# A change to a kernel

A Trainium2 kernel in raw Bass. Each change is traced through the code before it is run; then its result is given, and at the end why.

## The inputs

The reference program's inputs, by name, type and shape:

~~~text
x: float32 [3125, 32]
src: int32 [53125]
dst: int32 [53125]
edge_type_86: int32 [53125]
edge_weight: float32 [53125]
L0_gnn_weight: float32 [16, 32, 32]
L0_gnn_w_comp: float32 [86, 16]
L0_gnn_self_loop_weight: float32 [32, 32]
L0_gnn_A1_w: float32 [32, 32]
L0_gnn_A1_b: float32 [32]
L0_gnn_A2_w: float32 [32, 32]
L0_gnn_A2_b: float32 [32]
L0_gnn_rel_emb: float32 [86, 32]
~~~

## The kernel

This version passes the check below. Parts that the changes do not touch are left out, as marked.

~~~python
from collections import namedtuple
from contextlib import ExitStack
import numpy as np
import concourse.bass as bass
import concourse.mybir as mybir
from concourse.alu_op_type import AluOpType as ALU
F32 = mybir.dt.float32
BF16 = mybir.dt.bfloat16
I32 = mybir.dt.int32
U32 = mybir.dt.uint32
ACT = mybir.ActivationFunctionType
AX = mybir.AxisListType.X
P = 128
D = 32
NB = 16
EPS = 1e-5
SLOTS = 25
PARTS = (8, 7, 10)
WIDE = max(PARTS)
LEFT = PARTS[0] + PARTS[1]
BANKS = (slice(0, LEFT), slice(LEFT, SLOTS))
GC = 4
KT = NB * D // P
BPT = P // D
KEY = 4096
RECIP, SHIFT = 5243, 17
LW = D + 2
MW = WIDE * LW
TERMS = 3
SRCW = P + D
TABW = 3 * D
There = namedtuple("There", "ahead new turn weigh spread count")
def graph_kernel(nc, x, src, dst, etype, weight, bases, w_comp, self_w, a1_w, a1_b, a2_w, a2_b, rel_emb, out):
    N, E, R = x.shape[0], src.shape[0], w_comp.shape[0]
    ROWS = N // SLOTS
    PAD = N
    assert N == ROWS * SLOTS and ROWS < P
    CH = -(-E // (P * GC)) * GC
    GROUPS = CH // GC
    NBLK = 4
    BR = CH // NBLK
    FULL = E // P
    TAIL = E - FULL * P
    LASTROWS = FULL - (NBLK - 1) * BR
    assert CH == BR * NBLK and LASTROWS == BR - 1 and GROUPS % 4 == 0
    NT = -(-SLOTS // 4)
    TAB_CUTS = (0, 3, 5, NT)
    PIECES = len(TAB_CUTS) - 1
    SQ = 5
    QS = SLOTS // SQ
    src_tab = nc.dram_tensor("src_tab", [P * SLOTS, SRCW], F32).ap()
    dst_tab = nc.dram_tensor("dst_tab", [P * SLOTS, D], F32).ap()
    self_tab = nc.dram_tensor("self_tab", [P * SLOTS, D], F32).ap()
    x1_tab = nc.dram_tensor("x1_tab", [P * SLOTS, LW], F32).ap()
    chunk_tab = nc.dram_tensor("chunk_tab", [CH, 2 * P], F32).ap()
    type_tab = nc.dram_tensor("type_tab", [CH, P], BF16).ap()
    ctx = ExitStack()
    with ctx:
        def sb(name, shape, dt=F32):
            return ctx.enter_context(nc.sbuf_tensor(name, shape, dt))
        def sem(name):
            return ctx.enter_context(nc.semaphore(name))
        def need(eng, s, n):
            if not (isinstance(n, int) and n <= 0):
                eng.wait_ge(s, n)
        ident_i = sb("ident_i", [P, P], I32)
        ident = sb("ident", [P, P])
        iota_k = sb("iota_k", [P, 3 * P])
# ... lines 69 to 88 left out
        scratch = sb("scratch", [P, 4, 2 * CH])
# ... lines 90 to 92 left out
        k_all = sb("k_all", [P, 2, CH])
        lo_all = sb("lo_all", [P, 2, CH])
# ... lines 95 to 99 left out
        comp_p = sb("comp_p", [R, 3, NB], BF16)
        base_w = sb("base_w", [P, KT, D])
        w_raw = sb("w_raw", [D, 3, D])
        prod_w = sb("prod_w", [P, 4, TABW])
        bias_t = sb("bias_t", [P, 2, D])
        xT = sb("xT", [P, NT, P])
        dst_rows = sb("dst_rows", [P, SLOTS, D])
        self_rows = sb("self_rows", [P, SLOTS, D])
        stage = [sb(f"stage{i}", [P, 2, 2 * GC], U32) for i in range(2)]
        types_b = [sb(f"types_b{i}", [R, GC * P], BF16) for i in range(2)]
        type_hot = [sb(f"type_hot{i}", [R, GC * P], BF16) for i in range(2)]
        gx = [sb(f"gx{i}", [P, GC, SRCW]) for i in range(2)]
        gy = [sb(f"gy{i}", [P, GC, D]) for i in range(2)]
        compT = [sb(f"compT{i}", [3 * NB, GC * P], BF16) for i in range(2)]
        xsT = [sb(f"xsT{i}", [P, GC * P]) for i in range(2)]
        z_rows = sb("z_rows", [P, SLOTS * 2 * P])
        z = [z_rows[:, i * KT * GC * P:(i + 1) * KT * GC * P].rearrange("p (k e) -> p k e", k=KT) for i in range(2)]
        rows = z_rows[:, :].rearrange("p (s e) -> p s e", s=SLOTS)
        msgT = [sb(f"msgT{i}", [P, P]) for i in range(2)]
        yr = [sb(f"yr{i}", [P, GC, D]) for i in range(2)]
        prod = [sb(f"prod{i}", [P, GC, D]) for i in range(2)]
        score = [sb(f"score{i}", [P, GC]) for i in range(2)]
        score_r = [sb(f"score_r{i}", [P, GC]) for i in range(2)]
        att = [sb(f"att{i}", [P, GC]) for i in range(2)]
        row_hot = [sb(f"row_hot{i}", [P, GC, 3 * P], BF16) for i in range(2)]
        slot_hot = [sb(f"slot_hot{i}", [P, GC, MW], BF16) for i in range(2)]
        spread = [sb(f"spread{i}", [P, GC, TERMS, MW], BF16) for i in range(2)]
        wx = [sb(f"wx{i}", [P, GC, LW]) for i in range(2)]
        wx_rest = [sb(f"wx_rest{i}", [P, GC, LW]) for i in range(2)]
        wx_terms = [sb(f"wx_terms{i}", [P, GC, TERMS, LW], BF16) for i in range(2)]
        counts = sb("counts", [P, (CH + 1) * SLOTS])
        src_rows = counts[:, 0:SLOTS * SRCW].rearrange("p (s c) -> p s c", c=SRCW)
        chunk_no = sb("chunk_no", [P, CH])
        grew = [sb(f"grew{i}", [P, GC, SLOTS]) for i in range(2)]
        grew_at = [sb(f"grew_at{i}", [P, GC, SLOTS]) for i in range(2)]
        last_of = sb("last_of", [P, GC, SLOTS])
        last_f = sb("last_f", [P, SLOTS])
        last_chunk = sb("last_chunk", [P, SLOTS], U32)
        key_f = sb("key_f", [P, SLOTS])
        key_u = sb("key_u", [P, SLOTS], U32)
        last_src = sb("last_src", [P, SLOTS], U32)
        curr = sb("curr", [P, SLOTS, D])
        has_in = sb("has_in", [P, SLOTS])
        h0 = sb("h0", [P, SLOTS, D])
        h1 = sb("h1", [P, SLOTS, D])
        mean = sb("mean", [P, SLOTS])
        cen, sq = dst_rows, self_rows
        var = sb("var", [P, SLOTS])
        std = sb("std", [P, SLOTS])
        rstd = sb("rstd", [P, SLOTS])
        x1 = sb("x1", [P, SLOTS, LW])
        y_out = sb("y_out", [P, SLOTS, D])
        dst_stage = [sb(f"dst_stage{i}", [P, 2 * GC], U32) for i in range(2)]
        g1 = [gx[i][:, :, 0:LW] for i in range(2)]
        acc = ctx.enter_context(nc.psum_tensor("acc", [P, 2, 512], F32))
        sums = [acc[:, 0, 0:PARTS[0] * LW], acc[:, 0, PARTS[0] * LW:LEFT * LW], acc[:, 1, 0:PARTS[2] * LW]]
        rep_ps = ctx.enter_context(nc.psum_tensor("rep_ps", [P, 2, 512], F32))
        comp_ps = ctx.enter_context(nc.psum_tensor("comp_ps", [P, 512], F32))
        xs_ps = ctx.enter_context(nc.psum_tensor("xs_ps", [P, 512], F32))
        msgT_ps = ctx.enter_context(nc.psum_tensor("msgT_ps", [P, P], F32))
        rel_msg_ps = ctx.enter_context(nc.psum_tensor("rel_msg_ps", [P, 4, GC, D], F32))
# ... lines 161 to 215 left out
        term2_ready = sem("term2_ready")
        terms_ready = sem("terms_ready")
        dist_ready = sem("dist_ready")
        hot_ready = sem("hot_ready")
        slot_ready = sem("slot_ready")
        spread_ready = sem("spread_ready")
        scattered = sem("scattered")
        counted = sem("counted")
        grew_ready = sem("grew_ready")
        grew_at_ready = sem("grew_at_ready")
        last_kept = sem("last_kept")
        last_ready = sem("last_ready")
        rows_in = [sem(f"rows_in{i}") for i in range(QS)]
        last_src_ready = sem("last_src_ready")
        curr_in = [sem(f"curr_in{i}") for i in range(QS)]
        acc_read = sem("acc_read")
        var_ready = sem("var_ready")
        std_ready = sem("std_ready")
        x1_ready = sem("x1_ready")
        x1_stored = sem("x1_stored")
        staged1 = sem("staged1")
        gathered1 = [sem(f"gathered1{i}") for i in range(2)]
        slot_ready1 = sem("slot_ready1")
        dist_ready1 = sem("dist_ready1")
        wx_ready = sem("wx_ready")
        term1_ready1 = sem("term1_ready1")
        rest_ready1 = sem("rest_ready1")
        term2_ready1 = sem("term2_ready1")
        wx_terms_ready1 = sem("wx_terms_ready1")
        hot_ready1 = sem("hot_ready1")
        spread_ready1 = sem("spread_ready1")
        scattered1 = sem("scattered1")
        out_ready = sem("out_ready")
        out_stored = sem("out_stored")
        block = ctx.enter_context(nc.Block())
        def pairs(eng, first, last, step):
            with eng.Fori(first // 2, last // 2) as i:
                for b in range(2):
                    step(2 * i + b, b)
        def slots(eng, slot):
            def peeled(ts):
                for t in ts:
                    slot(t, t % 2, t // 2, There(t <= GROUPS - 2, t < GROUPS, 1 <= t <= GROUPS, 2 <= t <= GROUPS + 1,
                                                 3 <= t <= GROUPS + 2, 4 <= t <= GROUPS + 3))
            peeled(range(6))
            with eng.Fori(3, GROUPS // 2 - 1) as i:
                for b in range(2):
                    slot(2 * i + b, b, i, There(True, True, True, True, True, True))
            peeled(range(GROUPS - 2, GROUPS + 4))
        @block.sync
        def _(sp):
            nblk = "(b r) e -> r b e"
            def load_edges(tile, ap, s):
                full = ap[0:(NBLK - 1) * BR * P].rearrange("(b r e) -> r b e", r=BR, e=P)
                sp.dma_start(tile[:, 0:NBLK - 1, :], full).then_inc(s, 16)
                rest = ap[(NBLK - 1) * BR * P:FULL * P].rearrange("(r e) -> r e", e=P)
                sp.dma_start(tile[0:LASTROWS, NBLK - 1, :], rest).then_inc(s, 16)
                sp.dma_start(tile[LASTROWS:BR, NBLK - 1, 0:TAIL],
                             ap[FULL * P:E].rearrange("(r e) -> r e", r=1)).then_inc(s, 16)
            sp.wait_ge(x_padded, 1)
            sp.dma_start(x_sb[0:ROWS, :, :], x.rearrange("(r s) f -> r s f", s=SLOTS)).then_inc(x_loaded, 16)
            for a, w in enumerate((a1_w, a2_w, self_w)):
                sp.dma_start(w_raw[:, a, :], w).then_inc(par_loaded, 16)
            sp.dma_start(bias_t[:, 0, :], a1_b.rearrange("(r f) -> r f", r=1).to_broadcast([P, D])).then_inc(par_loaded, 16)
            sp.dma_start(bias_t[:, 1, :], a2_b.rearrange("(r f) -> r f", r=1).to_broadcast([P, D])).then_inc(par_loaded, 16)
            sp.wait_ge(edges_padded, 4)
            load_edges(src_n, src, idx_loaded)
            load_edges(dst_n, dst, idx_loaded)
            load_edges(typ_n, etype, typ_loaded)
            load_edges(wgt_n, weight, wgt_loaded)
            sp.dma_start(small_raw[:, 0:D], rel_emb).then_inc(small_loaded, 16)
            sp.dma_start(small_raw[:, D:D + NB], w_comp).then_inc(small_loaded, 16)
            sp.dma_start(base_w[:, :, :], bases.rearrange("b i o -> (b i) o").rearrange("(k m) o -> m k o", k=KT)
                         ).then_inc(base_loaded, 16)
            sp.wait_ge(typ_ready, 1)
            sp.dma_start(type_tab.rearrange(nblk, b=NBLK), typ_nb[:, :, :]).then_inc(types_stored, 16)
            sp.wait_ge(x_spread, BPT)
            def store_slots(tab, tile, ss, stored):
                sp.dma_start(tab.rearrange("(r s) f -> r s f", s=SLOTS)[:, ss, :], tile[:, ss, :]).then_inc(stored, 16)
            for first, last in zip(TAB_CUTS[:-1], TAB_CUTS[1:]):
                ss = slice(4 * first, min(4 * last, SLOTS))
                sp.wait_ge(tab_ready, last)
                store_slots(src_tab, src_rows, ss, src_stored)
                store_slots(dst_tab, dst_rows, ss, dst_stored)
            store_slots(self_tab, self_rows, slice(0, SLOTS), self_stored)
            sp.wait_ge(keys_ready, 1)
            sp.dma_start(chunk_tab.rearrange(nblk, b=NBLK), chunk_n[:, :, :]).then_inc(chunk_stored, 16)
            sp.wait_ge(types_stored, 16)
            def load_types(t, b):
                need(sp, type_hot_ready, t - 1)
                sp.dma_start(types_b[b][:, :],
                             type_tab[bass.ds(t * GC, GC), :].rearrange("(a c) e -> a (c e)", a=1).to_broadcast([R, GC * P])
                             ).then_inc(types_loaded[b], 16)
            load_types(0, 0)
            load_types(1, 1)
            pairs(sp, 2, GROUPS, load_types)
            for q in range(QS):
                ss = slice(q * SQ, (q + 1) * SQ)
                sp.wait_ge(x1_ready, q + 1)
                sp.dma_start(x1_tab.rearrange("(r s) f -> r s f", s=SLOTS)[:, ss, :], x1[:, ss, :]).then_inc(x1_stored, 16)
            for n, ss in enumerate(BANKS):
                sp.wait_ge(out_ready, n + 1)
                sp.dma_start(out.rearrange("(r s) f -> r s f", s=SLOTS)[:, ss, :], y_out[0:ROWS, ss, :]
                             ).then_inc(out_stored, 16)
            for s, n in ((types_stored, 1), (chunk_stored, 1), (src_stored, PIECES), (dst_stored, PIECES), (self_stored, 1),
                         (x1_stored, QS), (out_stored, 2)):
                sp.wait_ge(s, 16 * n)
        @block.gpsimd
        def _(pool):
# ... lines 325 to 327 left out
            g.iota(rep_i[:, :, :], [[1, NB], [0, D]], base=0, channel_multiplier=-1).then_inc(pool_const, 1)
            g.iota(iota_k[:, :], [[1, 3 * P]], base=0, channel_multiplier=0, **small).then_inc(pool_const, 1)
            g.iota(iota_lx[:, :, :], [[1, WIDE], [0, LW]], base=0, channel_multiplier=0, **small).then_inc(pool_const, 1)
            g.iota(chunk_no[:, :], [[1, CH]], base=0, channel_multiplier=0, **small).then_inc(pool_const, 1)
            g.iota(type_id[:, :], [[0, 1]], base=0, channel_multiplier=1, **small).then_inc(pool_const, 1)
            g.iota(node_id[:, :], [[1, SLOTS]], base=0, channel_multiplier=SLOTS, **small).then_inc(pool_const, 1)
# ... lines 334 to 340 left out
            g.tensor_tensor(chunk_n[:, :, P:2 * P], src_nf[:, :, :],
                            pos_key[0:BR, :].unsqueeze(1).to_broadcast([BR, NBLK, P]), ALU.add).then_inc(keys_ready, 1)
            pool.wait_ge(src_stored, 16 * PIECES)
            pool.wait_ge(dst_stored, 16 * PIECES)
            pool.wait_ge(idx_copied, 1)
            def in_pairs(stage_pair, gather):
                def pair(p, c, ahead=True):
                    gather(p, c, 0)
                    if ahead:
                        stage_pair(p + 1, 1 - c, p)
                    gather(p, c, 1)
# ... lines 352 to 358 left out
            def stage_pair0(p, c, done):
                for b in range(2):
                    need(pool, gathered[b], done * (32 * GC))
                g.tensor_copy(stage[c][:, :, :], idx_all[:, :, bass.ds(p * 2 * GC, 2 * GC)]).then_inc(staged, 1)
# ... lines 363 to 376 left out
            pool.wait_ge(self_stored, 16)
            pool.wait_ge(last_ready, 1)
            for s in range(SLOTS):
                g.indirect_dma_start(rows[:, s, :], None, chunk_tab,
                                     bass.IndirectOffsetOnAxis(last_chunk[:, s:s + 1], 0)).then_inc(rows_in[s // SQ], 16)
            for s in range(SLOTS):
                if s % SQ == 0:
                    pool.wait_ge(last_src_ready, s // SQ + 1)
                g.indirect_dma_start(curr[:, s, :], None, self_tab,
                                     bass.IndirectOffsetOnAxis(last_src[:, s:s + 1], 0)).then_inc(curr_in[s // SQ], 16)
            pool.wait_ge(x1_stored, 16 * QS)
            def stage_pair1(p, c, done):
                for b in range(2):
                    need(pool, gathered1[b], done * (16 * GC))
                g.tensor_copy(dst_stage[c][:, :], idx_all[:, 1, bass.ds(p * 2 * GC, 2 * GC)]).then_inc(staged1, 1)
            def gather1(p, c, b):
                t = 2 * p + b
                need(pool, wx_ready, t - 1)
                pool.wait_ge(staged1, p + 1)
                pool.sem_inc(turns, 1)
                for j in range(GC):
                    at = slice(b * GC + j, b * GC + j + 1)
                    g.indirect_dma_start(g1[b][:, j, :], None, x1_tab, bass.IndirectOffsetOnAxis(dst_stage[c][:, at], 0)
                                         ).then_inc(gathered1[b], 16)
            in_pairs(stage_pair1, gather1)
        @block.tensor
        def _(pe):
            te = nc.tensor
            def clear_sums():
                for h in range(2):
                    te.matmul(acc[:, h, :], zeros[:, :], zrow[:, :], start=True, stop=True)
# ... lines 408 to 416 left out
            for j in range(NT):
                ns = min(4, SLOTS - 4 * j)
                pe.wait_ge(xT_copied, 1 if j < 4 else 3)
                if j >= 2:
                    pe.wait_ge(tab_ready, j - 1)
                te.matmul(rep_ps[:, j % 2, 0:ns * TABW], xT[0:ns * D, j, :],
                          prod_w[0:ns * D, 0:ns, :].rearrange("p s c -> p (s c)"),
                          start=True, stop=True).then_inc(products_ready, 1)
            pe.wait_ge(nat_ready, 2)
            pe.wait_ge(wgt_loaded, 48)
            for ps, tile in ((acc[:, 0, :], src_nf[:, :, :]), (acc[:, 1, :], chunk_n[:, :, 0:P]),
                             (comp_ps[:, :], wgt_n[:, :, :])):
                for b in range(NBLK):
                    m = te.transpose(ps[:, b * BR:(b + 1) * BR], tile[:, b, :], ident[0:BR, 0:BR])
                m.then_inc(edges_turned, 1)
            pe.wait_ge(idx_copied, 1)
            clear_sums()
            pe.wait_ge(tab_ready, NT)
            pe.wait_ge(w_copied, 1)
            pe.wait_ge(parts_ready, 1)
            pe.wait_ge(base_loaded, 16)
            def look_up_comp(t, b):
                pe.wait_ge(type_hot_ready, t + 1)
                need(pe, comp_copied, t)
                te.matmul(comp_ps[0:3 * NB, :], comp_p[:, :, :].rearrange("r a c -> r (a c)"), type_hot[b][:, :],
                          start=True, stop=True).then_inc(comp_ready, 1)
            def turn_x(t, b, chunks, got):
                if chunks[0] == 0:
                    need(pe, xs_copied, t)
                    pe.wait_ge(gathered[b], got)
                for j in chunks:
                    m = te.transpose(xs_ps[:, j * P:(j + 1) * P], gx[b][:, j, 0:P], ident[:, :])
                if chunks[-1] == GC - 1:
                    m.then_inc(xs_ready, 1)
            def look_up_rel(t, b):
                need(pe, yr_ready, t)
                need(pe, value_ready, t - 2)
                for j in range(GC):
                    for a in range(3):
                        m = te.matmul(rel_ps[:, b, j, :], type_hot[b][:, j * P:(j + 1) * P], rel_p[:, a, :],
                                      start=(a == 0), stop=(a == 2))
                m.then_inc(rel_ready, 1)
            def repeat_comp(t, b, k):
                if k == 0:
                    pe.wait_ge(comp_copied, t + 1)
                need(pe, z_ready, t * KT + k - 1)
                te.matmul(rep_ps[:, k % 2, :], rep[:, k * P:(k + 1) * P], compT[b][:, :],
                          start=True, stop=True).then_inc(rep_ready, 1)
            def add_part(b, j, h):
                cols = PARTS[h] * LW
                for a in range(TERMS):
                    m = te.matmul(sums[h], row_hot[b][:, j, h * P:(h + 1) * P], spread[b][:, j, a, 0:cols],
                                  start=False, stop=True, skip_group_check=True)
                return m
            def scatter(t, b, j, hs):
                if hs[0] == 0:
                    if j % 2 == 0:
                        pe.wait_ge(hot_ready, 2 * t + (j // 2 + 1))
                    pe.wait_ge(spread_ready, t * GC + j + 1)
                    need(pe, counted, t * GC + j)
                for h in hs:
                    m = add_part(b, j, h)
                if hs[-1] == 2:
                    m.then_inc(scattered, 1)
            def messages(t, b, k):
                if k == 0:
                    pe.wait_ge(z_ready, (t + 1) * KT)
                    need(pe, msgT_copied, t)
                for j in range(GC):
                    m = te.matmul(msgT_ps[j * D:(j + 1) * D, :], base_w[:, k, :], z[b][:, k, j * P:(j + 1) * P],
                                  start=(k == 0), stop=(k == KT - 1))
                if k == KT - 1:
                    m.then_inc(msgT_ready, 1)
            def turn_messages(t, b):
                pe.wait_ge(msgT_copied, t + 1)
                te.transpose(msg_ps[:, b, :, :].rearrange("p c f -> p (c f)"), msgT[b][:, :], ident[:, :]
                             ).then_inc(msg_ready, 1)
            def slot(t, b, half, has):
                got = (half + 1 if b == 0 else half + 2) * (32 * GC)
                for j in range(GC):
                    if has.new:
                        repeat_comp(t, b, j)
                    if has.turn:
                        messages(t - 1, 1 - b, j)
                    if has.ahead and j == 1:
                        look_up_comp(t + 1, 1 - b)
                    if has.ahead and j >= 2:
                        turn_x(t + 1, 1 - b, (0, 1) if j == 2 else (2, 3), got)
                    if has.ahead and j == GC - 1:
                        look_up_rel(t + 1, 1 - b)
                    if has.spread:
                        scatter(t - 3, 1 - b, j, (0, 1))
                    if has.turn and j == GC - 1:
                        turn_messages(t - 1, 1 - b)
                    if has.spread:
                        scatter(t - 3, 1 - b, j, (2,))
            look_up_comp(0, 0)
            turn_x(0, 0, range(GC), 32 * GC)
            look_up_rel(0, 0)
            slots(pe, slot)
            pe.wait_ge(acc_read, 1)
            pe.wait_ge(counted, CH)
            clear_sums()
            def scatter1(t, b):
                pe.wait_ge(hot_ready1, t + 1)
                for j in range(GC):
                    pe.wait_ge(spread_ready1, t * GC + (j + 1))
                    for h in range(3):
                        m = add_part(b, j, h)
                    m.then_inc(scattered1, 1)
            pairs(pe, 0, GROUPS, scatter1)
        @block.scalar
        def _(act):
            sc = nc.scalar
            def copy_comp(t, b):
                act.wait_ge(comp_ready, t + 1)
                need(act, rep_ready, (t - 1) * KT)
                sc.activation(compT[b][:, :], comp_ps[0:3 * NB, :], ACT.Copy).then_inc(comp_copied, 1)
            def copy_xs(t, b):
                act.wait_ge(xs_ready, t + 1)
                need(act, z_ready, (t - 1) * KT)
                sc.activation(xsT[b][:, :], xs_ps[:, :], ACT.Copy).then_inc(xs_copied, 1)
            def count(t, j):
                c = t * GC + j
                act.wait_ge(scattered, c + 1)
                for h, ss in enumerate(BANKS):
                    n = ss.stop - ss.start
                    m = sc.activation(counts[:, bass.ds(c * SLOTS + (SLOTS + ss.start), n)].unsqueeze(2),
                                      acc[:, h, 0:n * LW].rearrange("p (l f) -> p l f", f=LW)[:, :, D:D + 1], ACT.Copy)
                m.then_inc(counted, 1)
            def attention(t, b):
                act.wait_ge(score_ready, t + 1)
                sc.activation(score_r[b][:, :], score[b][:, :], ACT.Relu, scale=float(D) ** -0.5).then_inc(relu_ready, 1)
                act.wait_ge(relu_ready, t + 1)
                need(act, value_ready, t - 1)
                sc.activation(att[b][:, :], score_r[b][:, :], ACT.Tanh).then_inc(att_ready, 1)
            def row_dists(t, b, chunks):
                if chunks[0] == 0:
                    need(act, scattered, (t - 1) * GC)
                for j in chunks:
                    m = sc.activation(row_hot[b][:, j, :], iota_k[:, :], ACT.Abs, bias=neg_k[:, 1, bass.ds(t * GC + j, 1)])
                m.then_inc(dist_ready, 1)
            def row_hots(t, b, n):
                act.wait_ge(dist_ready, 2 * t + (n + 1))
                js = slice(2 * n, 2 * n + 2)
                sc.activation(row_hot[b][:, js, :], row_hot[b][:, js, :], ACT.Relu, bias=ones[:, 0:1], scale=-1.0
                              ).then_inc(hot_ready, 1)
            def slot(t, b, half, has):
                if has.spread:
                    count(t - 3, 0)
                if has.weigh:
                    act.wait_ge(value_ready, t - 1)
                    need(act, spread_ready, (t - 3) * GC)
                    sc.activation(wx_terms[b][:, :, 0, 0:D], wx[b][:, :, 0:D], ACT.Copy).then_inc(term1_ready, 1)
                    row_dists(t - 2, b, (0, 1))
                if has.spread:
                    count(t - 3, 1)
                if has.new:
                    attention(t, b)
                if has.ahead:
                    copy_comp(t + 1, 1 - b)
                if has.weigh:
                    act.wait_ge(rest_ready, t - 1)
                    sc.activation(wx_terms[b][:, :, 1, 0:D], wx_rest[b][:, :, 0:D], ACT.Copy).then_inc(term2_ready, 1)
                    row_dists(t - 2, b, (2, 3))
                if has.spread:
                    count(t - 3, 2)
                if has.weigh:
                    row_hots(t - 2, b, 0)
                if has.turn:
                    act.wait_ge(msgT_ready, t)
                    need(act, msg_ready, t - 2)
                    sc.activation(msgT[1 - b][:, :], msgT_ps[:, :], ACT.Copy).then_inc(msgT_copied, 1)
                if has.ahead:
                    copy_xs(t + 1, 1 - b)
                if has.weigh:
                    row_hots(t - 2, b, 1)
                if has.spread:
                    count(t - 3, 3)
            act.wait_ge(x_turned, 4)
            sc.activation(xT[:, 0:4, :], xs_ps[:, :].rearrange("p (j e) -> p j e", j=4), ACT.Copy).then_inc(xT_copied, 1)
            act.wait_ge(x_turned, NT)
            rest = rel_msg_ps[:, :, :, :].rearrange("p a c f -> p (a c f)").rearrange("p (j e) -> p j e", j=4)
            sc.activation(xT[:, 4:NT - 1, :], rest[:, 0:NT - 5, :], ACT.Copy).then_inc(xT_copied, 1)
            sc.activation(xT[0:D, NT - 1, :], rest[0:D, NT - 5, :], ACT.Copy).then_inc(xT_copied, 1)
            for r in range(BPT):
                sc.activation(src_rows[:, :, r * D:(r + 1) * D], x_sb[:, :, :], ACT.Copy).then_inc(x_spread, 1)
            copy_comp(0, 0)
            act.wait_ge(neg_k_ready, 1)
            copy_xs(0, 0)
            slots(act, slot)
            def norm_root(n, ss):
                act.wait_ge(var_ready, n)
                sc.activation(std[:, ss], var[:, ss], ACT.Sqrt, bias=eps_t[:, 0:1], scale=1.0 / D).then_inc(std_ready, 1)
            for q in range(QS):
                norm_root(q + 1, slice(q * SQ, (q + 1) * SQ))
            def slot1(t, b):
                act.wait_ge(wx_ready, t + 1)
                need(act, spread_ready1, (t - 1) * GC)
                sc.activation(wx_terms[b][:, :, 0, :], wx[b][:, :, :], ACT.Copy).then_inc(term1_ready1, 1)
                need(act, scattered1, (t - 1) * GC)
                for j in range(GC):
                    m = sc.activation(row_hot[b][:, j, :], iota_k[:, :], ACT.Abs, bias=neg_k[:, 0, bass.ds(t * GC + j, 1)])
                m.then_inc(dist_ready1, 1)
                act.wait_ge(rest_ready1, t + 1)
                sc.activation(wx_terms[b][:, :, 1, :], wx_rest[b][:, :, :], ACT.Copy).then_inc(term2_ready1, 1)
                act.wait_ge(dist_ready1, t + 1)
                sc.activation(row_hot[b][:, :, :], row_hot[b][:, :, :], ACT.Relu, bias=ones[:, 0:1], scale=-1.0
                              ).then_inc(hot_ready1, 1)
            for t in range(2):
                slot1(t, t)
            pairs(act, 2, GROUPS, slot1)
            norm_root(QS + 1, BANKS[0])
            norm_root(QS + 2, BANKS[1])
        @block.vector
        def _(ve):
            v = nc.vector
            done = [0]
            def link(ins):
                done[0] += 1
                ins.then_inc(dve, 1)
                ve.wait_ge(dve, done[0])
            def slots_b(ap, n=D):
                return ap.unsqueeze(2).to_broadcast([P, ap.shape[1], n])
# ... lines 641 to 645 left out
            ve.wait_ge(pool_const, 1)
            v.tensor_scalar(ident[:, :], ident_i[:, :], 0.0, None, ALU.is_equal).then_inc(dve_const, 1)
            v.memset(zeros[:, :], 0.0)
            v.memset(zrow[:, :], 0.0)
# ... lines 650 to 677 left out
            for a in range(2):
                ve.wait_ge(edges_turned, a + 1)
                m = v.tensor_copy(idx_all[:, a, :], acc[:, a, 0:CH])
            m.then_inc(idx_copied, 1)
            ve.wait_ge(small_loaded, 32)
            link(v.tensor_copy(small_bf[:, 0, :], small_raw[:, :]))
            link(v.tensor_tensor(small_res[:, 0, :], small_raw[:, :], small_bf[:, 0, :], ALU.subtract))
            link(v.tensor_copy(small_bf[:, 1, :], small_res[:, 0, :]))
            link(v.tensor_tensor(small_res[:, 1, :], small_res[:, 0, :], small_bf[:, 1, :], ALU.subtract))
            link(v.tensor_copy(small_bf[:, 2, :], small_res[:, 1, :]))
            v.tensor_copy(rel_p[:, :, :], small_bf[:, :, 0:D])
            v.tensor_copy(comp_p[:, :, :], small_bf[:, :, D:D + NB]).then_inc(parts_ready, 1)
            ve.wait_ge(edges_turned, 3)
            v.tensor_copy(w_all[:, :], comp_ps[:, 0:CH]).then_inc(w_copied, 1)
            v.memset(last_f[:, :], 0.0)
            v.memset(has_in[:, :], 0.0)
            def type_one_hot(t, b, got):
                ve.wait_ge(types_loaded[b], got)
                need(ve, rel_ready, t - 1)
                v.tensor_scalar(type_hot[b][:, :], types_b[b][:, :], type_id[0:R, 0:1], None,
                                ALU.is_equal).then_inc(type_hot_ready, 1)
            type_one_hot(0, 0, 16)
            link(v.tensor_copy(n_f[:, :, :], idx_all[:, :, :]))
            link(v.tensor_scalar(q_i[:, :, :], n_f[:, :, :], float(RECIP), None, ALU.mult))
            link(v.tensor_scalar(q_i[:, :, :], q_i[:, :, :], SHIFT, None, ALU.logical_shift_right))
            link(v.tensor_copy(row_f[:, :, :], q_i[:, :, :]))
            link(v.scalar_tensor_tensor(slot_f[:, :, :], row_f[:, :, :], -float(SLOTS), n_f[:, :, :], ALU.mult, ALU.add))
            link(v.tensor_scalar(n_f[:, :, :], slot_f[:, :, :], float(PARTS[0]), None, ALU.is_ge))
            link(v.scalar_tensor_tensor(part_f[:, :, :], slot_f[:, :, :], float(LEFT), n_f[:, :, :], ALU.is_ge, ALU.add))
            v.scalar_tensor_tensor(k_all[:, :, :], part_f[:, :, :], float(P), row_f[:, :, :], ALU.mult, ALU.add)
            link(v.scalar_tensor_tensor(slot_f[:, :, :], part_f[:, :, :], -float(PARTS[1]), slot_f[:, :, :],
                                        ALU.mult, ALU.add))
            link(v.scalar_tensor_tensor(lo_all[:, :, :], n_f[:, :, :], -float(PARTS[0] - PARTS[1]), slot_f[:, :, :],
                                        ALU.mult, ALU.add))
            v.tensor_scalar(neg_k[:, :, :], k_all[:, :, :], -1.0, None, ALU.mult).then_inc(neg_k_ready, 1)
            def times_x(t, b, k):
                ve.wait_ge(rep_ready, t * KT + (k + 1))
                if k == 0:
                    ve.wait_ge(xs_copied, t + 1)
                    need(ve, msgT_ready, t - 1)
                v.tensor_tensor(z[b][:, k, :], rep_ps[:, k % 2, :], xsT[b][:, :], ALU.mult).then_inc(z_ready, 1)
            def weigh(t, b):
                ve.wait_ge(msg_ready, t + 1)
                ve.wait_ge(att_ready, t + 1)
                need(ve, term1_ready, t - 1)
                v.tensor_tensor(wx[b][:, :, 0:D], msg_ps[:, b, :, :],
                                att[b][:, :].unsqueeze(2).to_broadcast([P, GC, D]), ALU.mult).then_inc(value_ready, 1)
            def take_rest(t, b):
                ve.wait_ge(term1_ready, t + 1)
                need(ve, term2_ready, t - 1)
                v.tensor_tensor(wx_rest[b][:, :, 0:D], wx[b][:, :, 0:D], wx_terms[b][:, :, 0, 0:D], ALU.subtract
                                ).then_inc(rest_ready, 1)
            def take_last_term(t, b):
                ve.wait_ge(term2_ready, t + 1)
                v.tensor_tensor(wx_terms[b][:, :, 2, 0:D], wx_rest[b][:, :, 0:D], wx_terms[b][:, :, 1, 0:D], ALU.subtract
                                ).then_inc(terms_ready, 1)
            def slot_one_hots(t, b, a, chunks, ready):
                for j in chunks:
                    m = v.tensor_scalar(slot_hot[b][:, j, :], iota_lx[:, :, :].rearrange("p l f -> p (l f)"),
                                        lo_all[:, a, bass.ds(t * GC + j, 1)], None, ALU.is_equal)
                m.then_inc(ready, 1)
            def spread_chunk(b, j, ready):
                v.tensor_tensor(spread[b][:, j, :, :].rearrange("p a (l f) -> p a l f", f=LW),
                                slot_hot[b][:, j, :].rearrange("p (l f) -> p l f", f=LW).unsqueeze(1)
                                .to_broadcast([P, TERMS, WIDE, LW]),
                                wx_terms[b][:, j, :, :].unsqueeze(2).to_broadcast([P, TERMS, WIDE, LW]),
                                ALU.mult).then_inc(ready, 1)
            def spread_msg(t, b, j):
                if j == 0:
                    ve.wait_ge(terms_ready, t + 1)
                    ve.wait_ge(slot_ready, 2 * t + 2)
                    need(ve, scattered, (t - 1) * GC)
                spread_chunk(b, j, spread_ready)
            def find_growth(t, b):
                ve.wait_ge(counted, (t + 1) * GC)
                after = counts[:, bass.ds(t * GC * SLOTS + SLOTS, GC * SLOTS)].rearrange("p (c s) -> p c s", s=SLOTS)
                prior = counts[:, bass.ds(t * GC * SLOTS, GC * SLOTS)].rearrange("p (c s) -> p c s", s=SLOTS)
                v.tensor_tensor(grew[b][:, :, :], after, prior, ALU.is_gt).then_inc(grew_ready, 1)
            def number_growth(t, b):
                ve.wait_ge(grew_ready, t + 1)
                v.tensor_tensor(grew_at[b][:, :, :], grew[b][:, :, :],
                                chunk_no[:, bass.ds(t * GC, GC)].unsqueeze(2).to_broadcast([P, GC, SLOTS]), ALU.mult
                                ).then_inc(grew_at_ready, 1)
            def keep_last(t, b):
                ve.wait_ge(grew_at_ready, t + 1)
                need(ve, last_kept, t)
                v.tensor_tensor(last_of[:, :, :], last_of[:, :, :], grew_at[b][:, :, :], ALU.max).then_inc(last_kept, 1)
            def slot(t, b, half, has):
                if has.spread:
                    spread_msg(t - 3, 1 - b, 0)
                if has.weigh:
                    weigh(t - 2, b)
                if has.new:
                    times_x(t, b, 0)
                    ve.wait_ge(rel_ready, t + 1)
                    ve.wait_ge(gathered[b], (half + 1) * (32 * GC))
                    v.tensor_tensor(yr[b][:, :, :], rel_ps[:, b, :, :], gy[b][:, :, :], ALU.add).then_inc(yr_ready, 1)
                if has.count:
                    find_growth(t - 4, b)
                if has.ahead:
                    type_one_hot(t + 1, 1 - b, (half + 1 if b == 1 else half) * 16 + 16)
                if has.spread:
                    spread_msg(t - 3, 1 - b, 1)
                if has.new:
                    ve.wait_ge(yr_ready, t + 1)
                    v.tensor_tensor(prod[b][:, :, :], yr[b][:, :, :], gx[b][:, :, P:SRCW], ALU.mult
                                    ).then_inc(prod_ready, 1)
                    times_x(t, b, 1)
                    ve.wait_ge(prod_ready, t + 1)
                    need(ve, relu_ready, t - 1)
                    v.tensor_reduce(score[b][:, :], prod[b][:, :, :], AX, ALU.add).then_inc(score_ready, 1)
                if has.weigh:
                    take_rest(t - 2, b)
                if has.count:
                    number_growth(t - 4, b)
                if has.weigh:
                    slot_one_hots(t - 2, b, 1, (0, 1), slot_ready)
                if has.spread:
                    spread_msg(t - 3, 1 - b, 2)
                if has.new:
                    times_x(t, b, 2)
                if has.count:
                    keep_last(t - 4, b)
                if has.weigh:
                    slot_one_hots(t - 2, b, 1, (2, 3), slot_ready)
                if has.spread:
                    spread_msg(t - 3, 1 - b, 3)
                if has.weigh:
                    take_last_term(t - 2, b)
                if has.new:
                    times_x(t, b, 3)
            ve.wait_ge(src_stored, 16 * PIECES)
            v.memset(counts[:, 0:SLOTS], 0.0)
            v.memset(last_of[:, :, :], 0.0)
            slots(ve, slot)
            ve.wait_ge(last_kept, GROUPS)
            link(v.tensor_reduce(last_f[:, :], last_of[:, :, :].rearrange("p c s -> p s c"), AX, ALU.max))
            v.tensor_copy(last_chunk[:, :], last_f[:, :]).then_inc(last_ready, 1)
            ve.wait_ge(scattered, CH)
            v.tensor_scalar(has_in[:, :], counts[:, CH * SLOTS:(CH + 1) * SLOTS], 0.0, None, ALU.is_gt)
            for h, ss in enumerate(BANKS):
                m = v.tensor_copy(h0[:, ss, :], acc[:, h, 0:(ss.stop - ss.start) * LW]
                                  .rearrange("p (l f) -> p l f", f=LW)[:, :, 0:D])
            link(m)
            v.memset(score[0][:, :], 0.0).then_inc(acc_read, 1)
            for q in range(QS):
                ss = slice(q * SQ, (q + 1) * SQ)
                ve.wait_ge(rows_in[q], 16 * SQ)
                for s in range(q * SQ, (q + 1) * SQ):
                    m = v.scalar_tensor_tensor(keyed[:, s, :], rows[:, s, 0:P], node_id[:, s:s + 1], rows[:, s, P:2 * P],
                                               ALU.is_equal, ALU.mult)
                link(m)
                link(v.tensor_reduce(key_f[:, ss], keyed[:, ss, :], AX, ALU.max))
                link(v.tensor_copy(key_u[:, ss], key_f[:, ss]))
                v.tensor_scalar(last_src[:, ss], key_u[:, ss], KEY - 1, None, ALU.bitwise_and).then_inc(last_src_ready, 1)
            def layer_norm(h, o, ss, n):
                link(v.tensor_reduce(mean[:, ss], h[:, ss, :], AX, ALU.add))
                link(v.tensor_scalar(mean[:, ss], mean[:, ss], 1.0 / D, None, ALU.mult))
                link(v.tensor_tensor(cen[:, ss, :], h[:, ss, :], slots_b(mean[:, ss]), ALU.subtract))
                link(v.tensor_tensor(sq[:, ss, :], cen[:, ss, :], cen[:, ss, :], ALU.mult))
                v.tensor_reduce(var[:, ss], sq[:, ss, :], AX, ALU.add).then_inc(var_ready, 1)
                ve.wait_ge(std_ready, n)
                link(v.reciprocal(rstd[:, ss], std[:, ss]))
                link(v.tensor_tensor(o[:, ss, 0:D], cen[:, ss, :], slots_b(rstd[:, ss]), ALU.mult))
            for q in range(QS):
                ss = slice(q * SQ, (q + 1) * SQ)
                ve.wait_ge(curr_in[q], 16 * SQ)
                link(v.tensor_tensor(h1[:, ss, :], h0[:, ss, :], curr[:, ss, :], ALU.add))
                link(v.scalar_tensor_tensor(h0[:, ss, :], h1[:, ss, :], 0.0, slots_b(has_in[:, ss]), ALU.max, ALU.mult))
                link(v.tensor_tensor(h1[:, ss, :], h0[:, ss, :], x_sb[:, ss, :], ALU.add))
                layer_norm(h1, x1, ss, q + 1)
                v.memset(score[0][:, :], 0.0).then_inc(x1_ready, 1)
            def spread_wx(t, b, j):
                if j == 0:
                    ve.wait_ge(wx_terms_ready1, t + 1)
                    ve.wait_ge(slot_ready1, 2 * t + 2)
                    need(ve, scattered1, (t - 1) * GC)
                spread_chunk(b, j, spread_ready1)
            def slot1(t, b, half, new=True, old=True):
                if new:
                    ve.wait_ge(gathered1[b], (half + 1) * (16 * GC))
# ... lines 859 to 867 left out
                if new:
                    ve.wait_ge(term1_ready1, t + 1)
                    v.tensor_tensor(wx_rest[b][:, :, :], wx[b][:, :, :], wx_terms[b][:, :, 0, :], ALU.subtract
                                    ).then_inc(rest_ready1, 1)
                if old:
                    spread_wx(t - 1, 1 - b, 2)
# ... lines 874 to 877 left out
                if new:
                    ve.wait_ge(term2_ready1, t + 1)
                    v.tensor_tensor(wx_terms[b][:, :, 2, :], wx_rest[b][:, :, :], wx_terms[b][:, :, 1, :], ALU.subtract
                                    ).then_inc(wx_terms_ready1, 1)
# ... lines 882 to 887 left out
            slot1(GROUPS, 0, GROUPS // 2, new=False)
            ve.wait_ge(scattered1, CH)
            for h, ss in enumerate(BANKS):
                n = ss.stop - ss.start
# ... lines 892 to 896 left out
            for n, ss in enumerate(BANKS):
                layer_norm(h0, y_out, ss, QS + n + 1)
                v.memset(score[0][:, :], 0.0).then_inc(out_ready, 1)
_INS = ["x", "src", "dst", "edge_type_86", "edge_weight", "L0_gnn_weight", "L0_gnn_w_comp", "L0_gnn_self_loop_weight",
        "L0_gnn_A1_w", "L0_gnn_A1_b", "L0_gnn_A2_w", "L0_gnn_A2_b", "L0_gnn_rel_emb"]
def kernel(**inputs):
# ... lines 903 to 908 left out
    for name in _INS:
        a = _np.ascontiguousarray(inputs[name])
        arrays[f"in_{name}_dram"] = a
        args.append(nc.dram_tensor(f"in_{name}_dram", a.shape, _mybir.dt.from_np(a.dtype), kind="ExternalInput").ap())
    shape = tuple(inputs["x"].shape)
    out = nc.dram_tensor("out_0_dram", shape, _mybir.dt.float32, kind="ExternalOutput").ap()
# ... lines 915 to 918 left out
~~~

## The check

Each version is built for the chip and then run in the instruction-level simulator with its race detector on. The run must end, and the outputs must be finite and agree with the reference within bounds. A version can fail by a data race, a semaphore race, a deadlock, NaN or inf, wrong values, a read of memory that it has not written, or a refusal by the build. The simulator fills memory that was never written with NaN and refuses most reads of bytes that still belong to an earlier tile. The race detector takes semaphore waits and drains, with what follows from them, as order. Queue order serves between TensorE's matmuls and transposes, except in the row-tile case below; on another engine it does not order a compute instruction's write after an earlier compute instruction's read, whatever the distance. It also counts as data races, when nothing orders them, two engines on one PSUM bank and 32-partition quadrant, reads included; two matmuls from different row tiles of one tiling mode into one bank and quadrant; and two Pool instructions in which different Q7 cores both read or both write the same 16 partitions, the cores being counted from each operand's start partition. A wait on an engine's compute instruction covers its earlier compute instructions. Most reads of SBUF or PSUM bytes last written under another tensor's name are refused, padding included.

## Change 1, to the kernel above

~~~diff
--- before.py
+++ after.py
@@ -48,6 +48,10 @@
     PIECES = len(TAB_CUTS) - 1
     SQ = 5
     QS = SLOTS // SQ
+    TG = 5
+    TC = TG * GC
+    TB = 4
+    assert TC % TB == 0 and TC * WIDE <= MW and TC * SLOTS <= 512 and TB // 2 * (TC // TB) * 3 * P <= GC * TERMS * MW
     src_tab = nc.dram_tensor("src_tab", [P * SLOTS, SRCW], F32).ap()
     dst_tab = nc.dram_tensor("dst_tab", [P * SLOTS, D], F32).ap()
     self_tab = nc.dram_tensor("self_tab", [P * SLOTS, D], F32).ap()
@@ -112,9 +116,7 @@
         gy = [sb(f"gy{i}", [P, GC, D]) for i in range(2)]
         compT = [sb(f"compT{i}", [3 * NB, GC * P], BF16) for i in range(2)]
         xsT = [sb(f"xsT{i}", [P, GC * P]) for i in range(2)]
-        z_rows = sb("z_rows", [P, SLOTS * 2 * P])
-        z = [z_rows[:, i * KT * GC * P:(i + 1) * KT * GC * P].rearrange("p (k e) -> p k e", k=KT) for i in range(2)]
-        rows = z_rows[:, :].rearrange("p (s e) -> p s e", s=SLOTS)
+        z = [sb(f"z{i}", [P, KT, GC * P]) for i in range(2)]
         msgT = [sb(f"msgT{i}", [P, P]) for i in range(2)]
         yr = [sb(f"yr{i}", [P, GC, D]) for i in range(2)]
         prod = [sb(f"prod{i}", [P, GC, D]) for i in range(2)]
@@ -128,11 +130,19 @@
         wx_rest = [sb(f"wx_rest{i}", [P, GC, LW]) for i in range(2)]
         wx_terms = [sb(f"wx_terms{i}", [P, GC, TERMS, LW], BF16) for i in range(2)]
         counts = sb("counts", [P, (CH + 1) * SLOTS])
+        rows = counts[:, 0:SLOTS * 2 * P].rearrange("p (s e) -> p s e", s=SLOTS)
+        assert SLOTS * 2 * P <= (CH - TC) * SLOTS
         src_rows = counts[:, 0:SLOTS * SRCW].rearrange("p (s c) -> p s c", c=SRCW)
         chunk_no = sb("chunk_no", [P, CH])
         grew = [sb(f"grew{i}", [P, GC, SLOTS]) for i in range(2)]
         grew_at = [sb(f"grew_at{i}", [P, GC, SLOTS]) for i in range(2)]
         last_of = sb("last_of", [P, GC, SLOTS])
+        tail_last = sb("tail_last", [P, SLOTS])
+        tail_hot = [spread[q // 2][:, :, :, :].rearrange("p c a m -> p (c a m)")
+                    [:, (q % 2) * (TC // TB) * 3 * P:(q % 2 + 1) * (TC // TB) * 3 * P]
+                    .rearrange("p (c k) -> p c k", k=3 * P) for q in range(TB)]
+        tail_slot_hot = slot_hot[0][:, 0, 0:TC * WIDE].rearrange("p (c l) -> p c l", l=WIDE)
+        tail_grew, tail_at = (scratch[:, i, 0:TC * SLOTS].rearrange("p (c s) -> p c s", s=SLOTS) for i in range(2))
         last_f = sb("last_f", [P, SLOTS])
         last_chunk = sb("last_chunk", [P, SLOTS], U32)
         key_f = sb("key_f", [P, SLOTS])
@@ -225,6 +235,9 @@
         grew_at_ready = sem("grew_at_ready")
         last_kept = sem("last_kept")
         last_ready = sem("last_ready")
+        tail_hot_ready = sem("tail_hot_ready")
+        tail_counted = sem("tail_counted")
+        tail_read = sem("tail_read")
         rows_in = [sem(f"rows_in{i}") for i in range(QS)]
         last_src_ready = sem("last_src_ready")
         curr_in = [sem(f"curr_in{i}") for i in range(QS)]
@@ -252,16 +265,18 @@
             with eng.Fori(first // 2, last // 2) as i:
                 for b in range(2):
                     step(2 * i + b, b)
-        def slots(eng, slot):
+        def slots(eng, slot, after={}):
             def peeled(ts):
                 for t in ts:
                     slot(t, t % 2, t // 2, There(t <= GROUPS - 2, t < GROUPS, 1 <= t <= GROUPS, 2 <= t <= GROUPS + 1,
-                                                 3 <= t <= GROUPS + 2, 4 <= t <= GROUPS + 3))
+                                                 3 <= t <= GROUPS + 2, 4 <= t < GROUPS + 4 - TG))
+                    if t in after:
+                        after[t]()
             peeled(range(6))
             with eng.Fori(3, GROUPS // 2 - 1) as i:
                 for b in range(2):
                     slot(2 * i + b, b, i, There(True, True, True, True, True, True))
-            peeled(range(GROUPS - 2, GROUPS + 4))
+            peeled(range(GROUPS - 2, GROUPS + 3))
         @block.sync
         def _(sp):
             nblk = "(b r) e -> r b e"
@@ -430,7 +445,6 @@
                     m = te.transpose(ps[:, b * BR:(b + 1) * BR], tile[:, b, :], ident[0:BR, 0:BR])
                 m.then_inc(edges_turned, 1)
             pe.wait_ge(idx_copied, 1)
-            clear_sums()
             pe.wait_ge(tab_ready, NT)
             pe.wait_ge(w_copied, 1)
             pe.wait_ge(parts_ready, 1)
@@ -513,7 +527,19 @@
             look_up_comp(0, 0)
             turn_x(0, 0, range(GC), 32 * GC)
             look_up_rel(0, 0)
-            slots(pe, slot)
+            def count_tail():
+                pe.wait_ge(tail_hot_ready, TB + 1)
+                for c in range(TC):
+                    hot = tail_hot[c // (TC // TB)][:, c % (TC // TB), :]
+                    for h, n in enumerate(PARTS):
+                        at = c * SLOTS + sum(PARTS[:h])
+                        m = te.matmul(acc[:, 0, at:at + n], hot[:, h * P:(h + 1) * P], tail_slot_hot[:, c, 0:n],
+                                      start=True, stop=True)
+                m.then_inc(tail_counted, 1)
+            def start_sums():
+                pe.wait_ge(tail_read, 1)
+                clear_sums()
+            slots(pe, slot, {1: count_tail, 2: start_sums})
             pe.wait_ge(acc_read, 1)
             pe.wait_ge(counted, CH)
             clear_sums()
@@ -689,8 +715,6 @@
             v.tensor_copy(comp_p[:, :, :], small_bf[:, :, D:D + NB]).then_inc(parts_ready, 1)
             ve.wait_ge(edges_turned, 3)
             v.tensor_copy(w_all[:, :], comp_ps[:, 0:CH]).then_inc(w_copied, 1)
-            v.memset(last_f[:, :], 0.0)
-            v.memset(has_in[:, :], 0.0)
             def type_one_hot(t, b, got):
                 ve.wait_ge(types_loaded[b], got)
                 need(ve, rel_ready, t - 1)
@@ -809,18 +833,25 @@
             ve.wait_ge(src_stored, 16 * PIECES)
             v.memset(counts[:, 0:SLOTS], 0.0)
             v.memset(last_of[:, :, :], 0.0)
-            slots(ve, slot)
-            ve.wait_ge(last_kept, GROUPS)
-            link(v.tensor_reduce(last_f[:, :], last_of[:, :, :].rearrange("p c s -> p s c"), AX, ALU.max))
-            v.tensor_copy(last_chunk[:, :], last_f[:, :]).then_inc(last_ready, 1)
-            ve.wait_ge(scattered, CH)
-            v.tensor_scalar(has_in[:, :], counts[:, CH * SLOTS:(CH + 1) * SLOTS], 0.0, None, ALU.is_gt)
-            for h, ss in enumerate(BANKS):
-                m = v.tensor_copy(h0[:, ss, :], acc[:, h, 0:(ss.stop - ss.start) * LW]
-                                  .rearrange("p (l f) -> p l f", f=LW)[:, :, 0:D])
-            link(m)
-            v.memset(score[0][:, :], 0.0).then_inc(acc_read, 1)
-            for q in range(QS):
+            def tail_one_hots(qs):
+                n = TC // TB
+                for q in qs:
+                    v.tensor_tensor(tail_hot[q], iota_k[:, :].unsqueeze(1).to_broadcast([P, n, 3 * P]),
+                                    k_all[:, 1, CH - TC + q * n:CH - TC + (q + 1) * n].unsqueeze(2)
+                                    .to_broadcast([P, n, 3 * P]), ALU.is_equal).then_inc(tail_hot_ready, 1)
+            def find_tail_last():
+                ve.wait_ge(tail_counted, 1)
+                link(v.tensor_scalar(tail_grew, acc[:, 0, 0:TC * SLOTS].rearrange("p (c s) -> p c s", s=SLOTS), 0.0, None,
+                                     ALU.is_gt))
+                link(v.tensor_tensor(tail_at, tail_grew, chunk_no[:, CH - TC:CH].unsqueeze(2).to_broadcast([P, TC, SLOTS]),
+                                     ALU.mult))
+                v.tensor_reduce(tail_last[:, :], tail_at.rearrange("p c s -> p s c"), AX, ALU.max).then_inc(tail_read, 1)
+            def find_last_chunk():
+                ve.wait_ge(last_kept, GROUPS - TG)
+                link(v.tensor_reduce(last_f[:, :], last_of[:, :, :].rearrange("p c s -> p s c"), AX, ALU.max))
+                link(v.tensor_tensor(last_f[:, :], last_f[:, :], tail_last[:, :], ALU.max))
+                v.tensor_copy(last_chunk[:, :], last_f[:, :]).then_inc(last_ready, 1)
+            def find_last_src(q):
                 ss = slice(q * SQ, (q + 1) * SQ)
                 ve.wait_ge(rows_in[q], 16 * SQ)
                 for s in range(q * SQ, (q + 1) * SQ):
@@ -830,6 +861,23 @@
                 link(v.tensor_reduce(key_f[:, ss], keyed[:, ss, :], AX, ALU.max))
                 link(v.tensor_copy(key_u[:, ss], key_f[:, ss]))
                 v.tensor_scalar(last_src[:, ss], key_u[:, ss], KEY - 1, None, ALU.bitwise_and).then_inc(last_src_ready, 1)
+            v.tensor_tensor(tail_slot_hot, iota_k[:, 0:WIDE].unsqueeze(1).to_broadcast([P, TC, WIDE]),
+                            lo_all[:, 1, CH - TC:CH].unsqueeze(2).to_broadcast([P, TC, WIDE]), ALU.is_equal
+                            ).then_inc(tail_hot_ready, 1)
+            tail_one_hots((0, 1))
+            def two_pieces():
+                find_last_src(2)
+                find_last_src(3)
+            slots(ve, slot, {0: lambda: tail_one_hots((2, 3)), 1: find_tail_last, GROUPS - 2: find_last_chunk,
+                             GROUPS - 1: lambda: find_last_src(0), GROUPS: lambda: find_last_src(1),
+                             GROUPS + 1: two_pieces, GROUPS + 2: lambda: find_last_src(4)})
+            ve.wait_ge(scattered, CH)
+            v.tensor_scalar(has_in[:, :], counts[:, CH * SLOTS:(CH + 1) * SLOTS], 0.0, None, ALU.is_gt)
+            for h, ss in enumerate(BANKS):
+                m = v.tensor_copy(h0[:, ss, :], acc[:, h, 0:(ss.stop - ss.start) * LW]
+                                  .rearrange("p (l f) -> p l f", f=LW)[:, :, 0:D])
+            link(m)
+            v.memset(score[0][:, :], 0.0).then_inc(acc_read, 1)
             def layer_norm(h, o, ss, n):
                 link(v.tensor_reduce(mean[:, ss], h[:, ss, :], AX, ALU.add))
                 link(v.tensor_scalar(mean[:, ss], mean[:, ss], 1.0 / D, None, ALU.mult))
~~~

### Trace

1. Inventory, in diff order.
 - Constants: TG=5, TC=20, TB=4, with asserts on sizes.
 - z: z_rows is dropped and z becomes two tiles.
 - rows: now a view of `counts`, with `assert SLOTS * 2 * P <= (CH - TC) * SLOTS`.
 - New tile tail_last. tail_hot views spread[0/1], tail_slot_hot views slot_hot[0], tail_grew and tail_at view scratch.
 - New semaphores tail_hot_ready, tail_counted, tail_read.
 - slots(): gains `after`; has.count ends at t < GROUPS-1; the last peeled slot is GROUPS+2.
 - PE: the first clear_sums is removed; count_tail runs after slot 1 and start_sums after slot 2, both on acc.
 - DVE: the last_f and has_in memsets are removed; the tail functions are new; find_last_chunk and find_last_src move into the slots; the has_in and h0 reads follow the slots.

2. Sizes. MW = 10*34 = 340. The asserts give TC*WIDE = 200 ≤ 340, TC*SLOTS = 500 ≤ 512, and 2*5*384 = 3840 ≤ 4*3*340 = 4080. The 500 fp32 columns fit acc bank 0. The 6400 words of rows end at or below column (CH-20)*25 of counts. On space, 6400 words of z_rows become 2*4*512 = 4096, and tail_last adds 25, so SBUF use falls.

3. Does the tail count compute the right thing? hot[:, h*128:(h+1)*128] marks row and part, tail_slot_hot marks the slot within the part, and `at = c * SLOTS + sum(PARTS[:h])` starts at 0, 8, 15 in each chunk. Contraction runs over the 128 edges of one chunk. Each `start=True` clears the bits of the bank but not the data, as the Trainium skill's PSUM page states, and no column is written twice, so all 500 counts survive. Operands are bf16 SBUF and the output is fp32 PSUM, which is legal.

4. Who fills those operands before PE reads them? tail_slot_hot increments tail_hot_ready once, q=0,1 twice, and q=2,3 twice after slot 0: total 5. PE waits `tail_hot_ready, TB + 1` = 5. k_all and lo_all are complete through the link after lo_all. iota_k and chunk_no precede type_id in the Pool order, and type_one_hot already needs type_id; the wait itself lies in lines left out.

5. Are the borrowed buffers overwritten too early? slot_one_hots first writes slot_hot[0] at t=2, and spread_msg first writes spread[0] at t=3. DVE passes `tail_counted, 1` after slot 1, so both writes follow PE's reads. tail_grew in scratch is written after the linked scratch readers that are printed. Where keyed lives is in lines left out, so its overlap with anything live in the slots cannot be judged.

6. Can count_tail and find_tail_last block each other? PE's slot 1 needs z_ready, yr_ready and type_hot_ready from DVE's slots 0 and 1, all issued before DVE's wait. DVE's slot 1 needs rep_ready from PE's slot 1, issued before count_tail. Then tail_counted, tail_read, and start_sums after PE's slot 2; DVE does not need start_sums until slot 3. No cycle appears. acc bank 0 passes PE, DVE, PE on tail_counted and tail_read, and ACT first reads acc for count(0,0), after scattered 1. clear_sums now precedes scatter(0) by PE order and covers both banks.

7. Growth range. has.count is true for t=4 (group 0) through a middle t=10 (group 6) to t=GROUPS-2 (group GROUPS-6): GROUPS-5 groups, matching `last_kept, GROUPS - TG`. The 20 tail chunks are the remaining 5 groups. last_f is fully written by the reduce, and tail_last is read after a link that covers its producer.

8. May rows be written into counts while the slots still run? At t=GROUPS-2 find_growth(GROUPS-6) waits counted ≥ (GROUPS-5)*4 = CH-20, so chunks through CH-21 are stored. Later counts start at column (CH-20)*25+25, above rows' end. DVE's last reads below that precede last_ready, and Pool gathers only after `last_ready, 1`. The gathers' bytes are therefore ordered against ACT and DVE.

9. Pool order: gathers for rows are all issued before the first wait on last_src_ready, and find_last_src waits only rows_in[q] ≥ 80. The edge gathers must have been issued by DVE's slot GROUPS-1, which waits on them; gather0's own waits are partly left out. last_src(0) to (4) increment last_src_ready in the order Pool expects. No hang shows.

10. The removed waits need a list. find_growth for t = GROUPS-5 to GROUPS-1 no longer runs, and each contained `ve.wait_ge(counted, (t + 1) * GC)`. The last of them, in slot GROUPS+3, waited counted ≥ GROUPS*4 = CH. DVE's highest wait on counted is now CH-20. Does anything else order DVE after the final ACT count?

11. The reads that relied on it follow the slots: `ve.wait_ge(scattered, CH)`, then `v.tensor_scalar(has_in[:, :], counts[:, CH * SLOTS:(CH + 1) * SLOTS], ...)`. ACT's count for c = CH-1 writes exactly these columns: c*SLOTS + SLOTS = CH*SLOTS, 15 columns from bank 0 and then 10 from bank 1. It begins with `act.wait_ge(scattered, c + 1)`, that is, scattered ≥ CH. Both engines are thus released by the same PE increment, and nothing puts the ACT write before the DVE read.

12. Could an indirect path close it? PE's `need(pe, counted, t * GC + j)` before the last scatter gives counted ≥ CH-1, so scattered = CH carries all counts except the last. DVE's other ACT waits in slot GROUPS+2 concern terms of group GROUPS-1, completed before the last scatter. find_last_src(4) waits only on rows_in and links to DVE itself. PE's `pe.wait_ge(counted, CH)` comes after acc_read and orders PE, not DVE. So the path stays open.

13. The same gap touches PSUM. DVE's h0 copies read acc banks 0 and 1 after scattered CH, while ACT's count(CH-1) reads column D of the same banks on all partitions. The PSUM page of the Trainium skill says two engines on one bank and quadrant at once collide, reads against reads included.

14. Weighing. The unordered ACT write and DVE read of counts' last 25 columns exist on every schedule, along with the unordered acc reads; the race detector should report them. If DVE runs first it would also meet NaN fill in those columns, which is a consequence of the same missing order. Remaining changes close on printed waits, apart from keyed. The forecast is a data race, after the loss of the final `counted` ≥ CH wait on VectorE.

Verdict before the run: it fails with a data race (chance of passing: 4 in 100).

### Result

The version read memory that it had not written, or went out of bounds.

~~~text
RuntimeError: Attempt to read data for sbuf tensor counts (id: 86) accessed memory that's uninitialized
~~~

## Trying a fix

Steps 10 to 12 found this fault: the message's uninitialized read of `counts` (id: 86) fits the `has_in` read of columns `CH * SLOTS` onward. VectorE must wait for `counted` ≥ `CH` before it, which also covers step 13's PSUM reads.

~~~diff
--- before.py
+++ after.py
@@ -873,4 +873,5 @@
                              GROUPS + 1: two_pieces, GROUPS + 2: lambda: find_last_src(4)})
             ve.wait_ge(scattered, CH)
+            ve.wait_ge(counted, CH)
             v.tensor_scalar(has_in[:, :], counts[:, CH * SLOTS:(CH + 1) * SLOTS], 0.0, None, ALU.is_gt)
             for h, ss in enumerate(BANKS):
~~~

ScalarE increments `counted` on the second copy of each chunk, so `CH` puts both final copies before the `has_in` read and the `h0` reads of `acc`. ScalarE needs only `scattered` and earlier VectorE work to get there, so no cycle arises, and no space is added. The stopped run may have hidden another fault, chiefly around `keyed`, whose placement is not printed and which is now written inside the slots. That risk is modest, and a pass is likely. Chance of passing: 88 in 100.

The patched version passed the check.

The run confirms that the added wait removes the refused read and that no race then shows, in `keyed` or elsewhere; the patched version was not run on a chip. It cures the fault and keeps the whole change. The `h0` copies now start after ScalarE's last copies, an order that the shared `acc` banks need anyway. Replacing the `scattered` wait with the new one would serve too, since ScalarE's last `count` itself waits on `scattered`.

## Why change 1 failed

A wait on a common cause does not order a sibling's write; this follows from the code. Before the change, `find_growth(GROUPS - 1)` carried the missing wait. A chip could be harmed too (not run): the Trainium skill's overview page says engines synchronize only through semaphores, so `has_in` could come from stale bytes, and the collision of step 13 could spoil the reads of `acc`.

The trace in hindsight. Steps 10 to 13 reached the cause; step 14 chose the wrong report. Step 12 errs in a detail that leaves its conclusion standing: in slot `GROUPS + 2` VectorE has no wait on ScalarE, since `spread_msg` waits on `terms_ready` and `slot_ready`, which VectorE raises itself, and on `scattered`. Step 14 said "If DVE runs first it would also meet NaN fill in those columns, which is a consequence of the same missing order", and ranked the race above it, assuming without a check that the detector would speak before the read was refused.

The printed code gave two facts to weigh. No printed line writes the 25 columns earlier, so a read that comes first is an uninitialized read, not merely an unordered one. And both engines are freed by one increment: VectorE's next instruction is the read, while ScalarE must run an activation from `acc` for each of two banks before all columns are filled. An early read was therefore a real possibility, and the check lists reads of unwritten memory as a failure of their own. Which report comes first is not fixed by the printed text.

Step 13's second fault, the `acc` bank conflict, is absent from the patched version, since the new wait precedes the `h0` copies.

To carry over. When a change shortens a loop whose body held a wait, compare the highest value still waited for with what reads after the loop need. Where the unprotected bytes have no earlier writer, expect an uninitialized read as well as a race.
